# Token-to-context alignment path, then a routed mixture of experts

A Trainium2 kernel in raw Bass, and a series of changes to it. Each change is traced through the code, then its result is given.

The kernel builds a cost table between tokens and context rows, derives an alignment mask, gathers context into the tokens, and then applies a gated mixture of 16 experts plus a shared two-half expert. Each engine has its own instruction queue, and semaphores order the queues against each other. In the routing part the tensor queue gathers and turns 32 tiles in groups of eight, the scalar and vector queues normalise and select experts, and the pool queue scatters rows into `slot_rows`. The shared expert runs in eight groups: `shared_h` fills `psT` and raises `h_ready`, the scalar queue raises `silu_ready`, `shared_act` raises `act_ready`, `shared_z` raises `z_ready`, and `shared_add` raises `z_used`. Groups below `EARLY` run before the expert pipeline over `SLOT_TILES` slots, and the others after it.

## The inputs

The reference program's inputs, by name, type and shape:

~~~text
x: float32 [4, 1024, 256]
ctx_1024: float32 [4, 77, 256]
L0_ffn_gate_w: float32 [16, 256]
L0_ffn_gate_b: float32 [16]
L0_ffn_We1: float32 [16, 256, 128]
L0_ffn_be1: float32 [16, 128]
L0_ffn_We2: float32 [16, 128, 256]
L0_ffn_be2: float32 [16, 256]
L0_ffn_We3: float32 [16, 256, 128]
L0_ffn_be3: float32 [16, 128]
L0_ffn_ws1: float32 [256, 256]
L0_ffn_bs1: float32 [256]
L0_ffn_ws2: float32 [256, 256]
L0_ffn_bs2: float32 [256]
L0_ffn_ws3: float32 [256, 256]
L0_ffn_bs3: float32 [256]
~~~

## The kernel

This version passes the check below. Parts that the changes do not touch are left out, as marked.

~~~python
import concourse.bass as bass
from concourse import mybir
ALU = mybir.AluOpType
ACT = mybir.ActivationFunctionType
AX = mybir.AxisListType
F32 = mybir.dt.float32
BF16 = mybir.dt.bfloat16
I32 = mybir.dt.int32
P = 128
QUAD = 32
B, S, D = 4, 1024, 256
CTX = 77
KC = D // P
CH = S // QUAD
W = CH + 1
CUT = 16
PARTS = ((0, CUT), (CUT, 40), (40, CTX))
NT = CTX + QUAD - 1
MASK_CUTS = (72, 36, 12, 0)
MASK_HALF = 36
TILES = B * S // P
TOK = B * S
E = 16
G = 4
I = 128
MS = 2
SLOT_TILES = (2 * TOK + E * (P - 1)) // P
SPARE_TILES = 16
RG = TOK + P
ROW = D + 2
WD = D + 2
XW = D + E
DUMP = 2 * TOK
BIG = 1e30
TINY = 1.2e-38
EPS = 1e-5
ROUND = 1.5 * 2.0 ** 23
GT = 8
EARLY = 6
CONSTS = 9
def build(nc, x, ctx, gate_w, gate_b, we1, be1, we2, be2, we3, be3, ws1, bs1, ws2, bs2, ws3, bs3, out):
    def sb(name, shape, dt=F32):
        return nc.alloc_sbuf_tensor(name, shape, dt)
    def ps(name, shape, dt=F32):
        return nc.alloc_psum_tensor(name, shape, dt)
    def sem(name):
        return nc.alloc_semaphore(name)
    cost_skew = nc.dram_tensor("cost_skew", (P, NT * W), F32, kind="Internal").ap()
    mask_skew = nc.dram_tensor("mask_skew", (P, NT * CH), BF16, kind="Internal").ap()
    slot_rows = nc.dram_tensor("slot_rows", (E * RG + SPARE_TILES * P, ROW), F32, kind="Internal").ap()
    results = nc.dram_tensor("results", (DUMP, D), F32, kind="Internal").ap()
    top = [(nc.sbuf_base + 63) // 64 * 64]
    def size(shape, dt):
        n = 2 if dt is BF16 else 4
        for k in shape[1:]:
            n *= k
        return (n + 31) // 32 * 32
    def place(name, shape, dt=F32, at=None):
        cursor = top if at is None else at
        off = cursor[0]
        cursor[0] = off + size(shape, dt)
        assert cursor[0] <= nc.sbuf_usable_end, (name, cursor[0])
        return nc.alloc_sbuf_tensor_at(name, shape, dt, offset=off)
    ident = place("ident", [P, P])
    identb = place("identb", [P, P], BF16)
    ones = place("ones", [P, QUAD])
    stats = place("stats", [P, CH, 6])
    sm = place("sm", [P, 10, CH])
# ... lines 69 to 77 left out
    w2 = place("w2", [P, E, WD])
    sw1 = place("sw1", [P, KC, MS * I])
    sw3 = place("sw3", [P, KC, MS * I])
    sw2 = place("sw2", [P, MS, D])
    sb1 = place("sb1", [P, MS])
    sb3 = place("sb3", [P, MS])
    gwT = place("gwT", [P, KC, E])
    gb = place("gb", [P, E])
    fill = place("fill", [P, ROW])
    before = place("before", [P, P], BF16)
    onesb = place("onesb", [P, P], BF16)
    base_e = place("base_e", [P, E], BF16)
    ids = place("ids", [P, TILES])
# ... lines 91 to 102 left out
    R = place("R", [P, NT + 1, W])
    m_at = top[0]
    M = place("M", [P, NT, W])
# ... lines 106 to 108 left out
    F = place("F", [P, NT, W])
    v_at = top[0]
    V = place("V", [P, NT + 1, W], BF16)
# ... lines 112 to 114 left out
    A = place("A", [P, NT + 1, W], BF16)
# ... lines 116 to 192 left out
    psZ = [[psT[1][j][:, :, :].rearrange("p a b -> p (a b)") for j in range(2)], [psC[j][:, :] for j in range(2)]]
    def z_bank(g, j):
        return psZ[0 if g < 2 else 1][j]
    w13f = w13[:, :, :, :].rearrange("p c e i -> p (c e i)")
    w2f = w2[:, :, :].rearrange("p e d -> p (e d)")
    b2f = b2[:, :, :].rearrange("p e d -> p (e d)")
    def live(i, c):
        return not isinstance(i, int) or 0 <= 8 * i + c < SLOT_TILES
    def head(i, c):
        return isinstance(i, int) and 8 * i + c < 0
    def load_expert(eng, regs, i, c):
        eng.reg_load(regs[c % 4], etab[0:1, bass.ds(8 * i + c, 1)])
    def expert(eng, regs, c):
        return eng.snap(regs[c % 4], min_val=0, max_val=(E - 1) * WD)
    LOOPS = (SLOT_TILES - 16) // 8
    def pipeline(eng, step):
        for c in range(-1, 15):
            step(0, c)
        with eng.Fori(1, LOOPS + 1) as i:
            for c in range(7, 15):
                step(i, c)
        for c in range(8 * LOOPS + 15, SLOT_TILES + 3):
            step(0, c)
# ... lines 216 to 266 left out
    x2_turned = sem("x2_turned")
    x2T_ready = sem("x2T_ready")
    shifted = sem("shifted")
    expd = sem("expd")
# ... lines 271 to 275 left out
    totals_ready = sem("totals_ready")
    fill_rows_ready = sem("fill_rows_ready")
    ids_staged = sem("ids_staged")
    tables_ready = sem("tables_ready")
# ... lines 280 to 294 left out
    h_ready = sem("h_ready")
    silu_ready = sem("silu_ready")
    act_ready = sem("act_ready")
    z_ready = sem("z_ready")
    z_used = sem("z_used")
    x_turned = sem("x_turned")
    xT_copied = sem("xT_copied")
    h_done = sem("h_done")
    w_act = sem("w_act")
    w_dve = sem("w_dve")
    silu_done = sem("silu_done")
    gated = sem("gated")
    y_done = sem("y_done")
    y_read = sem("y_read")
    id_copied = sem("id_copied")
    combined = sem("combined")
    etab_ready = sem("etab_ready")
    shared_small = sem("shared_small")
    tail_in = [sem(f"tail_in{i}") for i in range(4)]
    scattered = sem("scattered")
    split_step = sem("split_step")
    xs_loaded = [sem(f"xs_loaded{i}") for i in range(4)]
    res_out = [sem(f"res_out{i}") for i in range(8)]
    zeros_ready = sem("zeros_ready")
    bs2_loaded = sem("bs2_loaded")
    passed = sem("passed")
    xk_dram = x.rearrange("b (c k) d -> (b c) k d", k=CH)
    xn_dram = x.rearrange("b (t p) d -> p (b t) d", p=P)
    results_in = results.rearrange("(p t w) d -> p t w d", t=TILES, w=2)
    out_nat = out.rearrange("b (t p) d -> p (b t) d", p=P)
    with nc.Block() as block:
        @block.sync
        def _(sp):
            sp.dma_start(ctx_sb[:, :, :], ctx.rearrange("b i d -> i b d")).then_inc(ctx_loaded, 16)
            for g in range(4):
# ... lines 330 to 332 left out
            for n in range(0, NT, 16):
                k = min(16, NT - n)
                sp.dma_start(cost_skew[:, n * W:(n + k) * W], zeros[:, 0:k * W]).then_inc(pads_zeroed, 16)
            sp.wait_ge(pads_zeroed, 16 * ((NT + 15) // 16))
            for part, (lo, hi) in enumerate(PARTS):
                sp.wait_ge(cost_ready[part], 1)
                for b in range(B):
                    dst = bass.AP(tensor=cost_skew.tensor, offset=(b * QUAD * NT + lo) * W,
                                  ap=[[(NT + 1) * W, QUAD], [1, (hi - lo) * W]])
                    sp.dma_start(dst, cost[QUAD * b:QUAD * b + QUAD, lo:hi, :].rearrange("p i w -> p (i w)")
                                 ).then_inc(cost_out, 16)
                sp.wait_ge(cost_out, 16 * B * (part + 1))
# ... lines 345 to 358 left out
            sp.dma_start(sw3[:, :, :], ws3.rearrange("(c p) i -> p c i", p=P)).then_inc(shared_small, 16)
            sp.dma_start(sw2[:, :, :], ws2.rearrange("(c p) d -> p c d", p=P)).then_inc(shared_small, 16)
            with nc.allow_non_contiguous_dma(reason="two columns of biases"):
                sp.dma_start(sb1[:, :], bs1.rearrange("(m p) -> p m", p=P)).then_inc(shared_small, 16)
                sp.dma_start(sb3[:, :], bs3.rearrange("(m p) -> p m", p=P)).then_inc(shared_small, 16)
            sp.dma_start(gb[:, :], gate_b.partition_broadcast(P)).then_inc(shared_small, 16)
            sp.dma_start(bs2b[:, :], bs2.partition_broadcast(P)).then_inc(bs2_loaded, 16)
# ... lines 366 to 372 left out
            def read_rows(lo, hi):
                for b in range(B):
                    src = bass.AP(tensor=mask_skew.tensor, offset=(b * QUAD * NT + lo) * CH,
                                  ap=[[(NT + 1) * CH, QUAD], [1, (hi - lo) * CH]])
                    sp.dma_start(maskU[QUAD * b:QUAD * b + QUAD, lo:hi, :].rearrange("p i w -> p (i w)"),
                                 src).then_inc(mask_in, 16)
            for part, lo in enumerate(MASK_CUTS):
# ... lines 380 to 386 left out
            sp_row = [sp.alloc_register(f"sp_row{u}") for u in range(4)]
            sp.wait_ge(fill_rows_ready, 1)
            for e in range(E):
                sp.reg_load(sp_row[e % 4], fill_row[0:1, e:e + 1])
                at = sp.snap(sp_row[e % 4], min_val=e * RG, max_val=e * RG + TOK)
                sp.dma_start(slot_rows[bass.ds(at, P), :], fill[:, :]).then_inc(filled, 16)
            sp.wait_ge(h_ready, 2 * 4)
            sp.dma_start(b2[:, :, 0:D], be2.partition_broadcast(P)).then_inc(biases_loaded, 16)
            def load_slots(i, u):
                sp.reg_load(sp_row[u], rowtab[0:1, bass.ds(4 * i + u, 1)])
                at = sp.snap(sp_row[u], min_val=0, max_val=E * RG + (SPARE_TILES - 1) * P)
                sp.dma_start(xs[:, u, :], slot_rows[bass.ds(at, P), :]).then_inc(xs_loaded[u], 16)
            def load_later(i, u):
                sp.wait_ge(x_turned, 4 * i + u - 3)
                sp.wait_ge(id_copied, 4 * i + u - 3)
                load_slots(i, u)
            sp.wait_ge(etab_ready, 1)
            sp.wait_ge(spare_filled, 16 * SPARE_TILES)
            sp.wait_ge(filled, 16 * E)
            sp.wait_ge(scattered, 16 * 2 * TILES)
            for u in range(4):
                load_slots(0, u)
            with sp.Fori(1, SLOT_TILES // 4) as i:
                for u in range(4):
                    load_later(i, u)
            for u in range(SLOT_TILES % 4):
                load_later(SLOT_TILES // 4, u)
            for u in range(8):
                sp.wait_ge(res_out[u], 16 * len(range(u, SLOT_TILES, 8)))
            def load_results(g):
                sp.dma_start(back[:, g % 4, :, :, :], results_in[:, 4 * g:4 * g + 4, :, :]).then_inc(tail_in[g % 4], 16)
            for g in range(4):
                load_results(g)
            for g in range(8):
                sp.wait_ge(combined, g + 1)
# ... lines 422 to 426 left out
        def _(pool):
# ... lines 428 to 433 left out
            pool.affine_select(out=ident[:, :], in_=ident[:, :], compare_op=ALU.not_equal, fill=1.0, base=0,
                               pattern=[[-1, P]], channel_multiplier=1).then_inc(const_ready, 1)
            pool.memset(bs2_rows[:, :], 0.0).then_inc(bs2_zeroed, 1)
            pool.memset(onesb[:, :], 1.0).then_inc(pool_step, 1)
            pool.memset(before[:, :], 1.0).then_inc(pool_step, 1)
            pool.memset(low_e[:, :, :], TINY).then_inc(pool_step, 1)
# ... lines 440 to 444 left out
            pool.iota(rev_e[:, :], [[-1, E]], base=E, channel_multiplier=0,
                      allow_small_or_imprecise_dtypes=True).then_inc(const_ready, 1)
            pool.iota(first_row[:, :], [[RG, E]], base=0, channel_multiplier=0,
                      allow_small_or_imprecise_dtypes=True).then_inc(const_ready, 1)
            for n, (lo, each) in enumerate(((0, TOK // (P // 2)), (P // 2, P // (P // 2)))):
                pool.wait_ge(const_ready, 6 + n)
                pool.iota(base_e[lo:lo + P // 2, :], [[each, E]], base=0, channel_multiplier=0,
                          allow_small_or_imprecise_dtypes=True).then_inc(const_ready, 1)
            pool.wait_ge(const_ready, 8)
            pool.iota(ids[:, :], [[2, TILES]], base=0, channel_multiplier=2 * TILES,
                      allow_small_or_imprecise_dtypes=True).then_inc(const_ready, 1)
            pool.memset(fill[:, 0:D], 0.0).then_inc(fill_ready, 1)
            pool.iota(fill[:, D:ROW], [[1, 2]], base=DUMP, channel_multiplier=1,
                      allow_small_or_imprecise_dtypes=True).then_inc(fill_ready, 1)
            pool.wait_ge(ctx_loaded, 16)
            pool.tensor_copy(ctx_rest[:, :, :], ctx_sb[:, :, :])
# ... lines 461 to 478 left out
                pool.tensor_tensor(left, left, ctx_parts[:, part, :, D:XW], ALU.subtract).then_inc(split_step, 1)
                pool.wait_ge(split_step, 7 + 2 * part)
                ins = pool.tensor_copy(ctx_parts[:, part + 1, :, D:XW], left)
                if part == 0:
                    ins.then_inc(split_step, 1)
            ins.then_inc(parts_ready, 2)
            pool.wait_ge(mask_turned, 4)
            pool.iota(tile_no[:, :], [[1, SLOT_TILES]], base=0, channel_multiplier=0,
                      allow_small_or_imprecise_dtypes=True).then_inc(tables_ready, 1)
            pool.wait_ge(tables_ready, 1)
            pool.iota(tile_row[:, :], [[P, SLOT_TILES]], base=0, channel_multiplier=1,
                      allow_small_or_imprecise_dtypes=True).then_inc(tables_ready, 1)
            for T in range(TILES):
                pool.wait_ge(routed, T // GT + 1)
                pool.wait_ge(staged, T + 1)
                for w in range(2):
                    pool.indirect_dma_start(
                        out=slot_rows, out_offset=bass.IndirectOffsetOnAxis(ap=slot[:, w, T:T + 1], axis=0),
                        in_=stage[:, T, :], in_offset=None).then_inc(scattered, 16)
            def send(i, u):
                pool.wait_ge(y_read, 8 * i + u + 1)
                pool.sem_inc(passed, 1)
                pool.indirect_dma_start(
                    out=results, out_offset=bass.IndirectOffsetOnAxis(ap=idx[:, u:u + 1], axis=0),
                    in_=ys[:, u, :], in_offset=None, bounds_check=DUMP - 1,
                    oob_is_err=False).then_inc(res_out[u], 16)
            with pool.Fori(0, SLOT_TILES // 8) as i:
                for u in range(8):
                    send(i, u)
            for u in range(SLOT_TILES % 8):
                send(SLOT_TILES // 8, u)
        @block.scalar
        def _(act):
            act.dma_start(gw[:, :], gate_w).then_inc(weights_loaded, 16)
# ... lines 513 to 520 left out
            def copy_turned(n):
                act.wait_ge(turned, n + 1)
                if n >= 2:
                    act.wait_ge(dist_ready, n - 1)
                for c in range(KC):
                    ins = act.activation(xT[:, n % 2, c, :, :], psT[n % 2][c][:, :, :], ACT.Copy)
                ins.then_inc(xT_act, 1)
            def inverse_std(h):
                s = slice(CH // 2 * h, CH // 2 * (h + 1))
                act.wait_ge(var_ready, h + 1)
                act.activation(sm[:, 3, s], sm[:, 2, s], ACT.Ln).then_inc(log_ready, 1)
                act.wait_ge(log_ready, h + 1)
                act.activation(sm[:, 1, s], sm[:, 3, s], ACT.Exp, scale=-0.5).then_inc(std_ready, 1)
            def scaled(n):
                act.wait_ge(dist_ready, n + 1)
                act.wait_ge(norm_ready, n // 4 + 1)
                for k in range(4 * n, 4 * n + 4):
                    ins = act.activation(cost[:, :, 1 + k], psD[n % 2][:, k % 4, 0:CTX], ACT.Identity,
                                         scale=sm[:, 1, k:k + 1], bias=sm[:, 9, k:k + 1])
                ins.then_inc(dist_act, 1)
# ... lines 541 to 593 left out
            act.wait_ge(const_ready, CONSTS)
            act.activation(stage[:, :, D:D + 1], ids[:, :].unsqueeze(2), ACT.Copy).then_inc(ids_staged, 1)
            def turned2(n):
                act.wait_ge(x2_turned, n + 1)
                lo = n % 2 * 2 * P
                act.activation(x2T[:, n // 2, :, lo:lo + 2 * P],
                               psD[0][:, :, :].rearrange("p (c u) t -> p c (u t)", c=KC),
                               ACT.Copy).then_inc(x2T_ready, 1)
            def stage_tile(T):
                act.activation(stage[:, T, 0:D], xk[:, T, 0:D], ACT.Identity, scale=sm[:, 1, T:T + 1],
                               bias=sm[:, 4, T:T + 1]).then_inc(staged, 1)
            def exponentials(g):
                act.wait_ge(shifted, g + 1)
                act.activation(orig[:, GT * g:GT * g + GT, :], t1[:, :, :], ACT.Exp).then_inc(expd, 1)
            def shared_silu_half(g, m):
                act.wait_ge(h_ready, 2 * g + m + 1)
                if g >= 2:
                    act.wait_ge(z_ready, 2 * (g - 1))
                act.activation(silu[:, g % 2, m, :], psT[m][0][:, :, :].rearrange("p a b -> p (a b)"), ACT.Silu,
                               bias=sb1[:, m:m + 1]).then_inc(silu_ready, 1)
            act.wait_ge(shared_small, 96)
            for g in range(TILES // GT):
# ... lines 616 to 662 left out
        def _(pe):
# ... lines 664 to 686 left out
            def warm_up(n):
                for _ in range(n):
                    pe.matmul(psT[1][1][:, :, :].rearrange("p a b -> p (a b)"), onesb[:, :],
                              onesb[:, :].unsqueeze(1).to_broadcast([P, 4, P]), start=True, stop=True)
            def turn(n):
                h = n % 2
                pe.wait_ge(x_loaded[n // 2], 16)
                if n >= 2:
                    pe.wait_ge(xT_act, n - 1)
                for c in range(KC):
                    for k in range(4):
                        mm = pe.transpose(psT[h][c][:, k, :], xc[:, 4 * n + k, c * P:(c + 1) * P], ident[:, :])
                mm.then_inc(turned, 1)
# ... lines 700 to 730 left out
            def turn_nat(n):
                if n >= 2:
                    pe.wait_ge(nat_copied, n - 1)
                for c in range(KC):
                    for k in range(4):
                        mm = pe.transpose(psT[n % 2][c][:, k, :], xk[:, 4 * n + k, c * P:(c + 1) * P], ident[:, :])
                mm.then_inc(nat_turned, 1)
            def gate(n):
                pe.wait_ge(nat_copied, n + 1)
                for k in range(4):
                    for c in range(KC):
                        mm = pe.matmul(psL[:, 4 * n + k, :], xT[:, n % 2, c, k, :], gwT[:, c, :],
                                       start=(c == 0), stop=(c == KC - 1))
                mm.then_inc(x_gated, 1)
# ... lines 745 to 757 left out
            pe.matmul(psB, ident[:, :], bs2b[:, :], start=True, stop=False)
            pe.matmul(psB, minus[:, :], bs2_part[:, 0, :], start=False, stop=True).then_inc(bs2_left, 1)
            pe.wait_ge(bs2_step, 2)
            pe.matmul(psB, ident[:, :], bs2b[:, :], start=True, stop=False)
            pe.matmul(psB, minus[:, :], bs2_part[:, 0, :], start=False, stop=False)
            pe.matmul(psB, minus[:, :], bs2_part[:, 1, :], start=False, stop=True).then_inc(bs2_left, 1)
            pe.wait_ge(const_ready, CONSTS)
            pe.wait_ge(nat_copied, 8)
# ... lines 766 to 768 left out
            for q in range(4):
                dst = psT[q // 2][q % 2][0:CTX, :, :].rearrange("p a b -> p (a b)").bitcast(BF16)
                for k in range(8):
                    mm = pe.transpose(dst[:, k * P:(k + 1) * P], maskU[:, :, 8 * q + k], identb[:, :])
# ... lines 773 to 784 left out
            def turn2(n):
                pe.wait_ge(staged, 2 * n + 2)
                if n:
                    pe.wait_ge(x2T_ready, n)
                else:
                    pe.wait_ge(x_gate_ready, 1)
                for u in range(2):
                    for c in range(KC):
                        mm = pe.transpose(psD[0][:, 2 * c + u, :], stage[:, 2 * n + u, c * P:(c + 1) * P], ident[:, :])
                mm.then_inc(x2_turned, 1)
            def ranks(g):
                pe.wait_ge(oh_ready, g + 1)
                out_ = psR[:, GT * g:GT * g + GT, :]
                pe.matmul(out_, before[:, :], ohb[:, GT * g:GT * g + GT, :], start=True, stop=False)
                pe.matmul(out_, onesb[:, :], base_e[:, :].unsqueeze(1).to_broadcast([P, GT, E]), start=False, stop=False)
                if g:
                    pe.matmul(out_, onesb[:, :], prevb[:, g, :].unsqueeze(1).to_broadcast([P, GT, E]),
                              start=False, stop=False)
                for t in range(GT - 1):
                    later = GT - 1 - t
                    mm = pe.matmul(psR[:, GT * g + t + 1:GT * g + GT, :], onesb[:, :],
                                   ohb[:, GT * g + t, :].unsqueeze(1).to_broadcast([P, later, E]),
                                   start=False, stop=(t == GT - 2))
                mm.then_inc(ranked, 1)
            def shared_h(g, m):
                if g == 0:
                    pe.wait_ge(maskT_ready, B)
                    pe.wait_ge(maskT_act, B)
                elif m == 0 or g > 2:
                    pe.wait_ge(act_ready, 2 * g - 1 + m)
                else:
                    pe.wait_ge(z_used, 2 * g)
                for w, ps_ in ((sw1, psT[m][0]), (sw3, psT[m][1])):
                    for c in range(KC):
                        mm = pe.matmul(ps_[:, :, :].rearrange("p a b -> p (a b)"), w[:, c, m * P:(m + 1) * P],
                                       x2T[:, g, c, :], start=(c == 0), stop=(c == KC - 1))
                mm.then_inc(h_ready, 1)
            def shared_z(g):
                pe.wait_ge(act_ready, 2 * g + 2)
                for j in range(2):
                    if g == 2:
                        pe.wait_ge(x2_ready, TILES)
                        pe.wait_ge(fill_rows_ready, 2)
                    elif g > 2:
                        pe.wait_ge(z_used, 2 * (g - 1) + j + 1)
                    for u in range(2):
                        z = z_bank(g, j)[:, u * D:(u + 1) * D]
                        pe.matmul(z, onesb[0:3 * QUAD, :], bs2_rows[0:3 * QUAD, :], start=True, stop=False)
                        for m in range(MS):
                            mm = pe.matmul(z, silu[:, g % 2, m, (2 * j + u) * P:(2 * j + u + 1) * P], sw2[:, m, :],
                                           start=False, stop=(m == MS - 1))
                    mm.then_inc(z_ready, 1)
            pe.wait_ge(parts_ready, 3)
            pe.wait_ge(shared_small, 96)
            pe.wait_ge(bs2_split, 1)
            for T in range(GT + 5):
                gather(T)
            warm_up(6)
            for n in range(4):
                turn2(n)
            ranks(0)
            for T in range(GT + 5, 2 * GT):
                gather(T)
            for g in range(1, TILES // GT):
                n = GT * (g + 1)
                more = n < TILES
                if more:
                    gather(n)
                    gather(n + 1)
                if g >= 2:
                    shared_z(g - 2)
                pe.wait_ge(x2T_ready, 2 * g)
                shared_h(g - 1, 0)
                if more:
                    gather(n + 2)
                    gather(n + 3)
                turn2(4 * g)
                turn2(4 * g + 1)
                shared_h(g - 1, 1)
                turn2(4 * g + 2)
                turn2(4 * g + 3)
# ... lines 866 to 870 left out
            pe.wait_ge(x2_ready, TILES)
            pe.matmul(psN, onesb[:, :], prevb[:, TILES // GT, :], start=True, stop=True).then_inc(counted, 1)
            pe.wait_ge(x2T_ready, TILES // 2)
            for g in range(TILES // GT - 1, EARLY):
                shared_h(g, 0)
                shared_z(g - 1)
                shared_h(g, 1)
            shared_z(EARLY - 1)
            pe_expert = [pe.alloc_register(f"pe_expert{u}") for u in range(4)]
            def pe_step_of(i, c):
# ... lines 881 to 900 left out
                if live(i, c + 1):
                    load_expert(pe, pe_expert, i, c + 1)
                if live(i, c - 1):
                    e = expert(pe, pe_expert, c - 1)
                    pe.wait_ge(gated, q)
                    if not head(i, c - 3):
                        pe.wait_ge(y_read, q - 2)
                    pe.matmul(psY[(c - 1) % 2], hgT[:, (c - 1) % 2, :], w2f[:, bass.ds(e, D)],
                              start=True, stop=True).then_inc(y_done, 1)
            pe.wait_ge(etab_ready, 1)
            pe.wait_ge(expert_weights_loaded, 112)
            pe.wait_ge(z_used, 2 * EARLY)
            pipeline(pe, pe_step_of)
            pe.wait_ge(y_read, SLOT_TILES)
            for g in range(EARLY, 8):
                for m in range(MS):
                    shared_h(g, m)
                shared_z(g)
        @block.vector
        def _(dve):
            done = [0]
            def link(ins):
                done[0] += 1
                ins.then_inc(dve_step, 1)
                dve.wait_ge(dve_step, done[0])
            def start(ins):
                done[0] += 1
                ins.then_inc(dve_step, 1)
            def settle():
                dve.wait_ge(dve_step, done[0])
            def variance(s, ready):
                me, m2e, mo, m2o = (stats[:, s, i] for i in (1, 2, 4, 5))
                dve.tensor_tensor(sm[:, 6, s], m2e, m2o, ALU.add)
                link(dve.tensor_tensor(sm[:, 5, s], me, mo, ALU.subtract))
                link(dve.tensor_tensor(sm[:, 5, s], sm[:, 5, s], sm[:, 5, s], ALU.mult))
                link(dve.scalar_tensor_tensor(out=sm[:, 6, s], in0=sm[:, 5, s], scalar=D / 4.0, in1=sm[:, 6, s],
                                              op0=ALU.mult, op1=ALU.add))
                dve.tensor_scalar(sm[:, 2, s], sm[:, 6, s], 1.0 / D, EPS, ALU.mult, ALU.add).then_inc(ready, 1)
            def minus_mean(s):
                link(dve.tensor_tensor(sm[:, 7, s], stats[:, s, 1], stats[:, s, 4], ALU.add))
                dve.tensor_scalar(sm[:, 0, s], sm[:, 7, s], -0.5, None, ALU.mult)
            def half(h):
                return slice(CH // 2 * h, CH // 2 * (h + 1))
            def statistics(g):
                dve.wait_ge(x_loaded[g], 16)
                for k in range(8 * g, 8 * g + 8):
                    ins = dve.bn_stats(stats[:, k, :], xc[:, k, :])
                start(ins)
            def inverse_root(s):
                v, r, t = sm[:, 2, s], sm[:, 1, s], sm[:, 8, s]
                link(dve.tensor_tensor(t, r, r, ALU.mult))
                link(dve.tensor_tensor(t, t, v, ALU.mult))
                link(dve.tensor_scalar(t, t, -0.5, 1.5, ALU.mult, ALU.add))
                link(dve.tensor_tensor(r, r, t, ALU.mult))
            def norms(h):
                s = half(h)
                r, t = sm[:, 1, s], sm[:, 8, s]
                dve.wait_ge(std_ready, h + 1)
                inverse_root(s)
                link(dve.tensor_tensor(t, r, r, ALU.mult))
                dve.tensor_tensor(sm[:, 9, s], sm[:, 6, s], t, ALU.mult).then_inc(norm_ready, 1)
            def squared(n):
                dve.wait_ge(dist_ready, n + 1)
                dve.wait_ge(norm_ready, n // 4 + 1)
                for k in range(4 * n, 4 * n + 4):
                    ins = dve.tensor_scalar(cost[:, :, 1 + k], psD[n % 2][:, k % 4, 0:CTX], sm[:, 1, k:k + 1],
                                            sm[:, 9, k:k + 1], ALU.mult, ALU.add)
                ins.then_inc(dist_dve, 1)
# ... lines 969 to 998 left out
            def clip(part):
                lo, hi = PARTS[part]
                c = cost[:, lo:hi, 1:W]
                ins = dve.tensor_tensor(c, c, aa_row[:, lo:hi].unsqueeze(2).to_broadcast([P, hi - lo, CH]), ALU.add)
                if part == 0:
                    link(ins)
                    ins = dve.tensor_scalar(c, c, 0.0, None, ALU.max)
                ins.then_inc(clipped, 1)
            def refine(part):
                lo, hi = PARTS[part]
                c, r, d, i = (m[:, lo:hi, 1:W] for m in (cost, root, rest, inv))
                if part == 0:
                    dve.wait_ge(clipped, 1)
                dve.wait_ge(inverted, part + 1)
                link(dve.tensor_tensor(r, c, i, ALU.mult))
                link(dve.scalar_tensor_tensor(out=d, in0=r, scalar=-0.5, in1=i, op0=ALU.mult, op1=ALU.mult))
                dve.scalar_tensor_tensor(out=c, in0=d, scalar=1.5, in1=r, op0=ALU.add,
                                         op1=ALU.mult).then_inc(cost_ready[part], 1)
# ... lines 1017 to 1029 left out
            def left_wins(t):
                dve.tensor_tensor(M[:, t, 1:W], R[:, t + 1, 0:CH], M[:, t, 1:W], ALU.is_lt)
# ... lines 1032 to 1049 left out
            link(dve.memset(cst[:, :, CH:W], 1.0))
            dve.tensor_scalar(cst[:, :, CH:W], cst[:, :, CH:W], last_chunk[:, :], None, ALU.mult)
            def flags(t):
                return dve.scalar_tensor_tensor(out=cst[:, t, 0:CH], in0=F[:, t, 1:W], scalar=0.5, in1=M[:, t, 1:W],
                                                op0=ALU.mult, op1=ALU.max)
            left = list(range(1, QUAD)) + [0]
            link(flags(NT - 1))
            def rev(tns, t):
                return bass.AP(tensor=tns, offset=t * W + CH, ap=[[tns.shape[1] * W, P], [-1, W]])
            def path(t):
                return dve.scalar_tensor_tensor(out=mask[:, t, :], in0=V[:, t, 1:W], scalar=1.0,
                                                in1=A[:, t + 1, 0:CH], op0=ALU.is_ge, op1=ALU.subtract)
# ... lines 1062 to 1077 left out
            for b in range(B):
                for q in (0, 2):
                    src = psT[q // 2][q % 2][0:CTX, :, :].rearrange("p a b -> p (a b)").bitcast(BF16)
                    src = src.rearrange("i (k p) -> i p k", k=8)
                    ins = dve.tensor_copy(maskT[:, QUAD * b:QUAD * b + QUAD, 8 * q:8 * q + 8],
                                          src[:, QUAD * b:QUAD * b + QUAD, :])
                ins.then_inc(maskT_ready, 1)
            def x2_stats(T):
                dve.wait_ge(x2_ready, T + 1)
                return dve.bn_stats(stats[:, T, :], xk[:, T, 0:D])
            def take(*Ts):
                for T in Ts:
                    if T >= TILES:
                        continue
                    dve.wait_ge(gathered, T + 1)
                    dve.tensor_tensor(xk[:, T, :], psC[T % 2][:, 0:XW], xk[:, T, :], ALU.add).then_inc(x2_ready, 1)
                    if T % GT:
                        x2_stats(T - 1)
            def shared_act(g):
                for m in range(MS):
                    dve.wait_ge(silu_ready, 2 * g + m + 1)
                    dve.scalar_tensor_tensor(out=silu[:, g % 2, m, :],
                                             in0=psT[m][1][:, :, :].rearrange("p a b -> p (a b)"),
                                             scalar=sb3[:, m:m + 1], in1=silu[:, g % 2, m, :],
                                             op0=ALU.add, op1=ALU.mult).then_inc(act_ready, 1)
            def shared_add(g):
                for j in range(2):
                    n = 2 * g + j
                    dve.wait_ge(z_ready, n + 1)
                    pair = xk[:, 2 * n:2 * n + 2, 0:D]
                    dve.tensor_tensor(pair, z_bank(g, j).rearrange("p (t d) -> p t d", t=2), pair,
                                      ALU.add).then_inc(z_used, 1)
            def over_e(ap):
                return ap.unsqueeze(2).to_broadcast([P, GT, E])
            def line(a):
                return a[:, :, :].rearrange("p t e -> p (t e)")
            def select(g):
                s = slice(GT * g, GT * g + GT)
                po = orig[:, s, :]
                HE = GT * E
# ... lines 1118 to 1124 left out
                dve.tensor_tensor(hi, pr[:, :, 0], pr[:, :, 1], ALU.max)
                link(dve.tensor_tensor(lo, pr[:, :, 0], pr[:, :, 1], ALU.min))
                hi2, lo2 = (a.rearrange("p (g two) -> p g two", two=2) for a in (hi, lo))
                gsf, gkf, gpf = (line(a) for a in (gs, gk, gp))
                dve.tensor_tensor(gsf, hi2[:, :, 0], hi2[:, :, 1], ALU.max)
                dve.tensor_tensor(gkf, hi2[:, :, 0], hi2[:, :, 1], ALU.min)
                link(dve.tensor_tensor(gpf, lo2[:, :, 0], lo2[:, :, 1], ALU.max))
                link(dve.tensor_tensor(gkf, gkf, gpf, ALU.max))
# ... lines 1133 to 1156 left out
            def count(g):
                dve.wait_ge(oh_ready, g + 1)
                link(dve.tensor_reduce(t2[:, 0, :], ohb[:, GT * g:GT * g + GT, :].rearrange("p t e -> p e t"), AX.X,
                                       ALU.add))
                if g == 0:
                    dve.tensor_copy(prevb[:, 1, :], t2[:, 0, :])
                else:
                    ins = dve.tensor_tensor(prevb[:, g + 1, :], t2[:, 0, :], prevb[:, g, :], ALU.add)
                    if g == TILES // GT - 1:
                        ins.then_inc(totals_ready, 1)
            def weigh(g):
                s = slice(GT * g, GT * g + GT)
                link(dve.tensor_tensor(prod_w[:, :, :, :], orig[:, s, :].unsqueeze(1).to_broadcast([P, 2, GT, E]),
                                       oh[:, :, s, :], ALU.mult))
                return dve.tensor_reduce(wt[:, :, s], prod_w[:, :, :, :], AX.X, ALU.add)
            def place_rows(g):
                s = slice(GT * g, GT * g + GT)
                two = [P, 2, GT, E]
                dve.wait_ge(ranked, g + 1)
                link(dve.tensor_tensor(prod_s[:, :, :, :], psR[:, s, :].unsqueeze(1).to_broadcast(two), oh[:, :, s, :],
                                       ALU.mult))
                link(dve.tensor_reduce(slotf[:, :, :], prod_s[:, :, :, :], AX.X, ALU.add))
                if g == 0:
                    dve.wait_ge(ids_staged, 1)
                dve.tensor_copy(stage[:, s, D + 1:ROW], slotf[:, 0, :].unsqueeze(2))
                dve.tensor_copy(slot[:, :, s], slotf[:, :, :]).then_inc(routed, 1)
            dve.wait_ge(shared_small, 96)
            dve.wait_ge(const_ready, CONSTS)
            dve.wait_ge(x_nat, 64)
            dve.wait_ge(x_gate_ready, 1)
            take(*range(GT))
            for g in range(TILES // GT):
                s = slice(GT * g, GT * g + GT)
# ... lines 1190 to 1192 left out
                minus_mean(s)
                take(n, n + 1)
                dve.wait_ge(std2_ready, g + 1)
                inverse_root(s)
                start(dve.tensor_tensor(t1[:, :, :], xk[:, s, D:XW], over_e(sm[:, 1, s]), ALU.mult))
                dve.tensor_tensor(sm[:, 4, s], sm[:, 0, s], sm[:, 1, s], ALU.mult).then_inc(norm2_ready, 1)
                settle()
                link(dve.tensor_reduce(r1[:, :], t1[:, :, :], AX.X, ALU.max))
                dve.tensor_tensor(t1[:, :, :], t1[:, :, :], over_e(r1[:, :]), ALU.subtract).then_inc(shifted, 1)
                take(n + 2)
                select(g)
                count(g)
                if g:
                    weigh(g - 1)
                if g == 0:
                    take(n + 3)
                if g >= 2:
                    shared_add(g - 2)
                place_rows(g)
                if g:
                    take(n + 3)
                    shared_act(g - 1)
                take(*range(n + 4, n + GT))
            dve.wait_ge(counted, 1)
            dve.tensor_tensor(fill_row[:, :], psN, first_row[:, :], ALU.add).then_inc(fill_rows_ready, 1)
            start(dve.tensor_scalar(te[:, :], psN, (P - 1) / 2.0, 1.0 / P, ALU.add, ALU.mult))
            settle()
            dve.memset(one_e[:, :], 1.0).then_inc(fill_rows_ready, 1)
            link(dve.tensor_scalar(te[:, :], te[:, :], ROUND, None, ALU.add))
            link(dve.tensor_scalar(te[:, :], te[:, :], -ROUND, None, ALU.add))
            dve.tensor_scalar(jump[:, :], te[:, :], -float(P), float(RG), ALU.mult, ALU.add)
            link(dve.tensor_tensor_scan(tend[:, :], one_e[:, :], te[:, :], 0.0, ALU.mult, ALU.add))
            link(weigh(TILES // GT - 1))
            shared_add(TILES // GT - 2)
            sq = [P, SLOT_TILES, E]
            dve.wait_ge(tables_ready, 2)
            link(dve.tensor_tensor(passed_e[:, :, :], tend[:, :].unsqueeze(1).to_broadcast(sq),
                                   tile_no[:, :].unsqueeze(2).to_broadcast(sq), ALU.is_le))
            start(dve.tensor_tensor(jumps[:, :, :], passed_e[:, :, :], jump[:, :].unsqueeze(1).to_broadcast(sq), ALU.mult))
            shared_act(TILES // GT - 1)
            link(dve.tensor_reduce(tmp[:, 0:SLOT_TILES], passed_e[:, :, :], AX.X, ALU.add))
            dve.tensor_scalar(etab[:, :], tmp[:, 0:SLOT_TILES], float(E - 1), float(WD), ALU.min, ALU.mult)
            link(dve.tensor_reduce(rowf[:, :], jumps[:, :, :], AX.X, ALU.add))
            link(dve.tensor_tensor(rowf[:, :], rowf[:, :], tile_row[:, :], ALU.add))
            dve.tensor_copy(rowtab[:, :], rowf[:, :]).then_inc(etab_ready, 1)
            shared_add(TILES // GT - 1)
            for g in range(TILES // GT, EARLY):
                shared_act(g)
                shared_add(g)
            dve_expert = [dve.alloc_register(f"dve_expert{u}") for u in range(4)]
            def dve_step_of(i, c):
                q = 8 * i + c
                if live(i, c - 2):
                    r = c - 2
                    e = expert(dve, dve_expert, r)
                    dve.wait_ge(y_done, q - 1)
                    if not head(i, r - 8):
                        dve.wait_ge(res_out[r % 8], 16 * (i + r // 8))
# ... lines 1251 to 1275 left out
            def combine(g):
                dve.wait_ge(tail_in[g % 4], 16 * (g // 4 + 1))
                for w in range(2):
                    for T in range(4 * g, 4 * g + 4):
                        ins = dve.scalar_tensor_tensor(out=xk[:, T, 0:D], in0=back[:, g % 4, T % 4, w, :],
                                                       scalar=wt[:, w, T:T + 1], in1=xk[:, T, 0:D],
                                                       op0=ALU.mult, op1=ALU.add)
                    if w == 0:
                        link(ins)
                ins.then_inc(combined, 1)
# ... lines 1286 to 1291 left out
def kernel(**inputs):
# ... lines 1293 to 1300 left out
    for name in names:
        a = _np.ascontiguousarray(inputs[name])
        arrays[f"in_{name}"] = a
        args.append(nc.dram_tensor(f"in_{name}", a.shape, _mybir.dt.from_np(a.dtype), kind="ExternalInput").ap())
    out = nc.dram_tensor("out_0", (4, 1024, 256), _mybir.dt.float32, kind="ExternalOutput").ap()
# ... lines 1306 to 1309 left out
~~~

## The check

Each version is built for the chip and then run in the instruction-level simulator with its race detector on. The run must end, and the outputs must be finite and agree with the reference within bounds. A version can fail by a data race (a PSUM bank conflict among them), a semaphore race, a deadlock, NaN or inf, wrong values, a read of memory that it has not written, or a refusal by the build. The simulator fills memory that was never written with NaN and refuses most reads of bytes that still belong to an earlier tile.

## Change 1, to the kernel above

~~~diff
--- before.py
+++ after.py
@@ -36,7 +36,7 @@
 EPS = 1e-5
 ROUND = 1.5 * 2.0 ** 23
 GT = 8
-EARLY = 6
+EARLY = 5
 CONSTS = 9
 def build(nc, x, ctx, gate_w, gate_b, we1, be1, we2, be2, we3, be3, ws1, bs1, ws2, bs2, ws3, bs3, out):
     def sb(name, shape, dt=F32):
@@ -311,7 +311,7 @@
     etab_ready = sem("etab_ready")
     shared_small = sem("shared_small")
     tail_in = [sem(f"tail_in{i}") for i in range(4)]
-    scattered = sem("scattered")
+    scattered = [sem(f"scattered{w}") for w in range(2)]
     split_step = sem("split_step")
     xs_loaded = [sem(f"xs_loaded{i}") for i in range(4)]
     res_out = [sem(f"res_out{i}") for i in range(8)]
@@ -403,7 +403,8 @@
             sp.wait_ge(etab_ready, 1)
             sp.wait_ge(spare_filled, 16 * SPARE_TILES)
             sp.wait_ge(filled, 16 * E)
-            sp.wait_ge(scattered, 16 * 2 * TILES)
+            for w in range(2):
+                sp.wait_ge(scattered[w], 16 * TILES)
             for u in range(4):
                 load_slots(0, u)
             with sp.Fori(1, SLOT_TILES // 4) as i:
@@ -491,10 +492,13 @@
             for T in range(TILES):
                 pool.wait_ge(routed, T // GT + 1)
                 pool.wait_ge(staged, T + 1)
+                if T and T % 4 == 0:
+                    for w in range(2):
+                        pool.wait_ge(scattered[w], 16 * T)
                 for w in range(2):
                     pool.indirect_dma_start(
                         out=slot_rows, out_offset=bass.IndirectOffsetOnAxis(ap=slot[:, w, T:T + 1], axis=0),
-                        in_=stage[:, T, :], in_offset=None).then_inc(scattered, 16)
+                        in_=stage[:, T, :], in_offset=None).then_inc(scattered[w], 16)
             def send(i, u):
                 pool.wait_ge(y_read, 8 * i + u + 1)
                 pool.sem_inc(passed, 1)
@@ -814,6 +818,7 @@
                     pe.wait_ge(act_ready, 2 * g - 1 + m)
                 else:
                     pe.wait_ge(z_used, 2 * g)
+                pe.wait_ge(x2T_ready, min(2 * g + 2, TILES // 2))
                 for w, ps_ in ((sw1, psT[m][0]), (sw3, psT[m][1])):
                     for c in range(KC):
                         mm = pe.matmul(ps_[:, :, :].rearrange("p a b -> p (a b)"), w[:, c, m * P:(m + 1) * P],
@@ -1093,13 +1098,15 @@
                     dve.tensor_tensor(xk[:, T, :], psC[T % 2][:, 0:XW], xk[:, T, :], ALU.add).then_inc(x2_ready, 1)
                     if T % GT:
                         x2_stats(T - 1)
+            def shared_act_half(g, m):
+                dve.wait_ge(silu_ready, 2 * g + m + 1)
+                dve.scalar_tensor_tensor(out=silu[:, g % 2, m, :],
+                                         in0=psT[m][1][:, :, :].rearrange("p a b -> p (a b)"),
+                                         scalar=sb3[:, m:m + 1], in1=silu[:, g % 2, m, :],
+                                         op0=ALU.add, op1=ALU.mult).then_inc(act_ready, 1)
             def shared_act(g):
                 for m in range(MS):
-                    dve.wait_ge(silu_ready, 2 * g + m + 1)
-                    dve.scalar_tensor_tensor(out=silu[:, g % 2, m, :],
-                                             in0=psT[m][1][:, :, :].rearrange("p a b -> p (a b)"),
-                                             scalar=sb3[:, m:m + 1], in1=silu[:, g % 2, m, :],
-                                             op0=ALU.add, op1=ALU.mult).then_inc(act_ready, 1)
+                    shared_act_half(g, m)
             def shared_add(g):
                 for j in range(2):
                     n = 2 * g + j
@@ -1209,10 +1216,14 @@
                 if g >= 2:
                     shared_add(g - 2)
                 place_rows(g)
-                if g:
-                    take(n + 3)
-                    shared_act(g - 1)
-                take(*range(n + 4, n + GT))
+                if g == 0:
+                    take(*range(n + 4, n + GT))
+                elif n < TILES:
+                    take(n + 3, n + 4)
+                    shared_act_half(g - 1, 0)
+                    take(n + 5, n + 6)
+                    shared_act_half(g - 1, 1)
+                    take(n + 7)
             dve.wait_ge(counted, 1)
             dve.tensor_tensor(fill_row[:, :], psN, first_row[:, :], ALU.add).then_inc(fill_rows_ready, 1)
             start(dve.tensor_scalar(te[:, :], psN, (P - 1) / 2.0, 1.0 / P, ALU.add, ALU.mult))
~~~

This change lowers `EARLY` to 5, splits `scattered` into two semaphores with added `pool` waits, makes `shared_h` wait on `x2T_ready`, and interleaves `shared_act_half` with `take`. Two things are to be checked: whether each `scattered[w]` wait counts only scatters already issued, and whether both halves of every group raise `act_ready` before `shared_h`, `shared_z` and `shared_add` depend on them.

Each tile issues one DMA per `w`, adding 16 to `scattered[w]`. Ahead of tile `T`, tiles 0 to `T - 1` have been issued, so `16 * T` is their exact sum: 64 at `T` = 4. `sp` asks each semaphore for 512 after 32 tiles. These waits count only issued scatters.

On the vector queue `take(*range(GT))` covers tiles 0 to 7 and each trip covers `n` to `n + 7`, so `n` is 8, 16, 24, 32. Trip 1 issues group 0's halves and trip 2 group 1's. In trip 3 `elif n < TILES` is false, and the later `shared_act(TILES // GT - 1)` is group 3. Group 2 is skipped, leaving `act_ready` at 4.

On the tensor queue `shared_h(3, 0)` waits for `2 * g - 1 + m` = 5, with `shared_z(2)` behind it. The vector queue stops in `shared_add(TILES // GT - 2)` at `z_ready` 5, which only `shared_z(2)` supplies after groups 0 and 1 gave 4. Group 3's halves, the next `act_ready` increments, stand behind that wait. Neither queue can move.

Verdict: it deadlocks.

Result: the version deadlocked.

~~~text
DeadlockException: Deadlock detected!
simulate(): machine quiescent with 17 timeline(s) still parked — deadlock:
  core 0 I-1226: parked on SemWait { wait: SyncWait { sync_type: semaphore, id: 186, ant_name: Some("h_ready"), wait_mode: sem_ge_imm, wait_value: Some(7), wait_reg: None }, receive_overhead_ns: 4 }
  core 0 I-3011: parked on SemWait { wait: SyncWait { sync_type: semaphore, id: 188, ant_name: Some("act_ready"), wait_mode: sem_ge_imm, wait_value: Some(5), wait_reg: None }, receive_overhead_ns: 12 }
  core 0 I-370: parked on SemWait { wait: SyncWait { sync_type: semaphore, id: 186, ant_name: Some("h_ready"), wait_mode: sem_ge_imm, wait_value: Some(8), wait_reg: None }, receive_overhead_ns: 0 }
[cut]
~~~

## Change 2, to the kernel above

~~~diff
--- before.py
+++ after.py
@@ -1216,9 +1216,10 @@
             dve.wait_ge(counted, 1)
             dve.tensor_tensor(fill_row[:, :], psN, first_row[:, :], ALU.add).then_inc(fill_rows_ready, 1)
             start(dve.tensor_scalar(te[:, :], psN, (P - 1) / 2.0, 1.0 / P, ALU.add, ALU.mult))
+            dve.sem_inc(fill_rows_ready, 1)
             settle()
-            dve.memset(one_e[:, :], 1.0).then_inc(fill_rows_ready, 1)
             link(dve.tensor_scalar(te[:, :], te[:, :], ROUND, None, ALU.add))
+            dve.memset(one_e[:, :], 1.0)
             link(dve.tensor_scalar(te[:, :], te[:, :], -ROUND, None, ALU.add))
             dve.tensor_scalar(jump[:, :], te[:, :], -float(P), float(RG), ALU.mult, ALU.add)
             link(dve.tensor_tensor_scan(tend[:, :], one_e[:, :], te[:, :], 0.0, ALU.mult, ALU.add))
~~~

This change raises `fill_rows_ready` the second time by a `dve.sem_inc` ahead of `settle()`, and moves the `one_e` memset, now without an increment, one instruction later. Two things are to be checked: whether the read of `psN` into `te` has finished when `fill_rows_ready` reaches 2 and `shared_z` proceeds, and whether `one_e` is completely written before `tensor_tensor_scan` reads it.

`dve.sem_inc` is a sequencer instruction. The Trainium skill's page "PSUM — Partial Sum Buffer" states that such an increment waits only until earlier instructions are dispatched, not completed. The `psN` read into `te` raises `dve_step` alone. `fill_rows_ready` therefore reaches 2 once `fill_row`'s own increment joins the `sem_inc`, and `shared_z(2)` may pass with `te` unfinished, which the count of 2 was there to prevent: a fault.

The `one_e` memset is followed by a linked `dve.tensor_scalar` on `te` and by the write of `jump` before `dve.tensor_tensor_scan` reads it. The `link` makes the vector queue wait on `dve_step` for that `dve.tensor_scalar`, which is behind the memset in the same in-order queue, so the memset has completed too and `one_e` holds.

Count 1 breaks earlier. `sp.wait_ge(fill_rows_ready, 1)` was meant for the completed `dve.tensor_tensor(fill_row[:, :], psN, first_row[:, :], ALU.add)`. The `sem_inc` can now supply that 1 while the write is still in flight, and `sp.reg_load(sp_row[e % 4], fill_row[0:1, e:e + 1])` reads unwritten bytes. The `psN` fault comes second because its count of 2 includes the completion of `fill_row`.

Verdict: it reads memory that it has not written, or goes out of bounds.

Result: the version read memory that it had not written, or went out of bounds.

~~~text
RuntimeError: Attempt to read data for sbuf tensor fill_row_78 (id: 35) accessed memory that's uninitialized
~~~

## Change 3, to the kernel above

~~~diff
--- before.py
+++ after.py
@@ -491,6 +491,8 @@
             for T in range(TILES):
                 pool.wait_ge(routed, T // GT + 1)
                 pool.wait_ge(staged, T + 1)
+                if T and T % 4 == 0:
+                    pool.wait_ge(scattered, 16 * 2 * T)
                 for w in range(2):
                     pool.indirect_dma_start(
                         out=slot_rows, out_offset=bass.IndirectOffsetOnAxis(ap=slot[:, w, T:T + 1], axis=0),
@@ -814,6 +816,7 @@
                     pe.wait_ge(act_ready, 2 * g - 1 + m)
                 else:
                     pe.wait_ge(z_used, 2 * g)
+                pe.wait_ge(x2T_ready, min(2 * g + 2, TILES // 2))
                 for w, ps_ in ((sw1, psT[m][0]), (sw3, psT[m][1])):
                     for c in range(KC):
                         mm = pe.matmul(ps_[:, :, :].rearrange("p a b -> p (a b)"), w[:, c, m * P:(m + 1) * P],
~~~

This change makes `pool` wait on `scattered` before every fourth tile's pair of indirect DMAs, and makes every `shared_h` wait on `x2T_ready` before its matmuls. Two things are to be checked: whether `16 * 2 * T` equals the full count of the scatters issued by then, and whether the `turn2` calls that bring `x2T_ready` to `min(2 * g + 2, TILES // 2)` precede each `shared_h(g, m)` on the tensor queue.

Each tile of the pool loop issues two indirect DMAs, and each adds 16 to `scattered`. Ahead of tile `T` the queue has issued tiles 0 to `T - 1`, which is `2 * T` DMAs and a sum of `16 * 2 * T`: 128 at `T` = 4 and 896 at `T` = 28. An issued scatter has already passed its `routed` and `staged` waits, so nothing later on the pool queue is needed for it to land. The new wait ends, and the 64 scatters still sum to the 1024 that `sp` asks for.

`x2T_ready` rises once per `turn2`. Four calls precede the tensor loop and each of its three iterations issues four more, 16 in all. Iteration `g` executes `pe.wait_ge(x2T_ready, 2 * g)` ahead of `shared_h(g - 1, 0)`, and for that group the new count is the same: 2, 4, 6 for groups 0 to 2, with 4, 8 and 12 turns issued by then. Groups 3 to 7 ask for 8, 10, 12, 14 and 16, all behind `pe.wait_ge(x2T_ready, TILES // 2)`, which is 16. Each new wait repeats a count already passed.

Verdict: it passes the check.

Result: the version passed the check.

## Change 4, to the kernel above

~~~diff
--- before.py
+++ after.py
@@ -1093,13 +1093,15 @@
                     dve.tensor_tensor(xk[:, T, :], psC[T % 2][:, 0:XW], xk[:, T, :], ALU.add).then_inc(x2_ready, 1)
                     if T % GT:
                         x2_stats(T - 1)
+            def shared_act_half(g, m):
+                dve.wait_ge(silu_ready, 2 * g + m + 1)
+                dve.scalar_tensor_tensor(out=silu[:, g % 2, m, :],
+                                         in0=psT[m][1][:, :, :].rearrange("p a b -> p (a b)"),
+                                         scalar=sb3[:, m:m + 1], in1=silu[:, g % 2, m, :],
+                                         op0=ALU.add, op1=ALU.mult).then_inc(act_ready, 1)
             def shared_act(g):
                 for m in range(MS):
-                    dve.wait_ge(silu_ready, 2 * g + m + 1)
-                    dve.scalar_tensor_tensor(out=silu[:, g % 2, m, :],
-                                             in0=psT[m][1][:, :, :].rearrange("p a b -> p (a b)"),
-                                             scalar=sb3[:, m:m + 1], in1=silu[:, g % 2, m, :],
-                                             op0=ALU.add, op1=ALU.mult).then_inc(act_ready, 1)
+                    shared_act_half(g, m)
             def shared_add(g):
                 for j in range(2):
                     n = 2 * g + j
@@ -1209,10 +1211,14 @@
                 if g >= 2:
                     shared_add(g - 2)
                 place_rows(g)
-                if g:
-                    take(n + 3)
-                    shared_act(g - 1)
-                take(*range(n + 4, n + GT))
+                if g == 0:
+                    take(*range(n + 4, n + GT))
+                elif n < TILES:
+                    take(n + 3, n + 4)
+                    shared_act_half(g - 1, 0)
+                    take(n + 5, n + 6)
+                    shared_act_half(g - 1, 1)
+                    take(n + 7)
             dve.wait_ge(counted, 1)
             dve.tensor_tensor(fill_row[:, :], psN, first_row[:, :], ALU.add).then_inc(fill_rows_ready, 1)
             start(dve.tensor_scalar(te[:, :], psN, (P - 1) / 2.0, 1.0 / P, ALU.add, ALU.mult))
~~~

This change splits `shared_act` into two `shared_act_half` calls and, in the routing loop, interleaves them with `take` under the conditions `g == 0` and `n < TILES`. Two things are to be checked: whether every group's two halves are issued so that `act_ready` reaches each count `shared_h` and `shared_z` wait for, and whether the new order of `take` and `shared_act_half` forms no cycle with the tensor queue's order.

`take(*range(GT))` covers tiles 0 to 7 and each vector trip covers `n` to `n + 7`, so `n` is 8, 16, 24 and 32 for trips 0 to 3. Trip 1 issues both halves of group 0 and trip 2 both of group 1, which takes `act_ready` to 4. Trip 3 should serve group 2, but with `n` = 32 the test `elif n < TILES` is false and nothing is issued. The table code's `shared_act(TILES // GT - 1)` serves group 3, so group 2's halves are missing.

Inside its loop the tensor queue asks for at most `act_ready` 4, in `shared_z(1)`, and trips 1 and 2 supply that. After raising `counted` it reaches `shared_h(3, 0)`, which waits for `2 * g - 1 + m` = 5; `shared_z(2)` is queued behind it.

The vector queue passes `counted` and stops in `shared_add(TILES // GT - 2)` at `z_ready` 5. Groups 0 and 1 gave 4, and the fifth belongs to `shared_z(2)`. Group 3's halves, the next to raise `act_ready`, are queued behind that stop. Each queue waits for the other.

Verdict: it deadlocks.

Result: the version deadlocked.

~~~text
DeadlockException: Deadlock detected!
simulate(): machine quiescent with 33 timeline(s) still parked — deadlock:
  core 0 I-1211: parked on SemWait { wait: SyncWait { sync_type: semaphore, id: 186, ant_name: Some("h_ready"), wait_mode: sem_ge_imm, wait_value: Some(7), wait_reg: None }, receive_overhead_ns: 4 }
  core 0 I-2990: parked on DeviceAcquire { device: Engine { engine: PE, component: WAIT_STAGE }, role: OTHER, parts: DeviceParts { mask: 65535, mode: 0 } }
  core 0 I-2990: parked on SemWait { wait: SyncWait { sync_type: semaphore, id: 188, ant_name: Some("act_ready"), wait_mode: sem_ge_imm, wait_value: Some(5), wait_reg: None }, receive_overhead_ns: 29 }
  core 0 I-2991: parked on DeviceAcquire { device: Engine { engine: PE, component: WAIT_STAGE }, role: OTHER, parts: DeviceParts { mask: 65535, mode: 0 } }
[cut]
~~~

## Change 5, to the kernel above

~~~diff
--- before.py
+++ after.py
@@ -913,9 +913,11 @@
             pipeline(pe, pe_step_of)
             pe.wait_ge(y_read, SLOT_TILES)
             for g in range(EARLY, 8):
-                for m in range(MS):
-                    shared_h(g, m)
-                shared_z(g)
+                shared_h(g, 0)
+                if g > EARLY:
+                    shared_z(g - 1)
+                shared_h(g, 1)
+            shared_z(7)
         @block.vector
         def _(dve):
             done = [0]
@@ -1093,13 +1095,15 @@
                     dve.tensor_tensor(xk[:, T, :], psC[T % 2][:, 0:XW], xk[:, T, :], ALU.add).then_inc(x2_ready, 1)
                     if T % GT:
                         x2_stats(T - 1)
+            def shared_act_half(g, m):
+                dve.wait_ge(silu_ready, 2 * g + m + 1)
+                dve.scalar_tensor_tensor(out=silu[:, g % 2, m, :],
+                                         in0=psT[m][1][:, :, :].rearrange("p a b -> p (a b)"),
+                                         scalar=sb3[:, m:m + 1], in1=silu[:, g % 2, m, :],
+                                         op0=ALU.add, op1=ALU.mult).then_inc(act_ready, 1)
             def shared_act(g):
                 for m in range(MS):
-                    dve.wait_ge(silu_ready, 2 * g + m + 1)
-                    dve.scalar_tensor_tensor(out=silu[:, g % 2, m, :],
-                                             in0=psT[m][1][:, :, :].rearrange("p a b -> p (a b)"),
-                                             scalar=sb3[:, m:m + 1], in1=silu[:, g % 2, m, :],
-                                             op0=ALU.add, op1=ALU.mult).then_inc(act_ready, 1)
+                    shared_act_half(g, m)
             def shared_add(g):
                 for j in range(2):
                     n = 2 * g + j
~~~

This change reorders the final tensor loop so that `shared_z(g - 1)` runs between the two `shared_h` halves of group `g`, and factors `shared_act_half` out of `shared_act`. Two things are to be checked: whether the `act_ready`, `z_ready` and `z_used` waits of the tail can all be met in the new order, and whether `psT` and `silu` are overwritten only after their last readers finish.

With `EARLY` = 6 the tail order is h(6,0), h(6,1), h(7,0), z(6), h(7,1), z(7). `shared_h(7, 0)` waits for `act_ready` 13, and `shared_z(6)` behind it for 14. Group 6's halves supply both: they need `silu_ready` 13 and 14, which need `h_ready` 13 and 14 and `z_ready` 10, all from tensor work ahead of `shared_h(7, 0)`. The `z_used` counts 11 and 12 in `shared_z(6)` were passed in `pe.wait_ge(z_used, 2 * EARLY)`. `shared_h(7, 1)` asks for 14 again. `shared_z(7)` asks for `act_ready` 16 and `z_used` 13 and 14, with group 7's `shared_h` and `shared_z(6)` already issued. Every wait looks back.

`shared_h(7, 0)` overwrites `psT[0]`. Its readers are group 6's first silu and first vector half; the half waits on `silu_ready`, so 13 covers both, and 14 likewise covers `psT[1]`. `shared_z` of groups 6 and 7 writes `psC`. Group 7 overwrites `silu[:, 1]` after `z_ready` 12, when `shared_z(5)` has read it, while `shared_z(6)` reads `silu[:, 0]`.

Verdict: it passes the check.

Result: the version passed the check.
